# A change to a kernel

A Trainium2 kernel in Tile for eight cores. Each change is traced through the code before it is run; then its result is given, and at the end why.

## The inputs

From the reference program:

~~~python
kernel_name = 'mk_adj_ffn_d1_adj_r2_c822c0'
~~~

The reference program's inputs, by name, type and shape, before any split over the cores:

~~~text
x: bfloat16 [128, 128, 128]
adj: bfloat16 [128, 128, 128]
L0_gnn_W_rel: bfloat16 [128, 128]
L0_gnn_b_rel: bfloat16 [128]
L0_gnn_W_root: bfloat16 [128, 128]
L0_gnn_ln_gamma: bfloat16 [128]
L0_gnn_ln_beta: bfloat16 [128]
L0_ffn_Wg: bfloat16 [128, 8]
L0_ffn_bg: bfloat16 [8]
L0_ffn_W1: bfloat16 [8, 128, 256]
L0_ffn_b1: bfloat16 [8, 256]
L0_ffn_W2: bfloat16 [8, 256, 128]
L0_ffn_b2: bfloat16 [8, 128]
~~~

## The kernel

This version passes the check below. Lines that stand in the diff are not repeated here, as marked.

~~~python
from concourse import mybir
import concourse.bass as bass
from concourse.masks import make_identity
from concourse.libnrt import (
    PhysicalAddress,
    get_dma_mask_from_physical,
    logical_to_physical_core_id,
)
BF = mybir.dt.bfloat16
F32 = mybir.dt.float32
ALU = mybir.AluOpType
ACTF = mybir.ActivationFunctionType
ENG = mybir.EngineType
EPS = 1e-5
CADD = 0.25
BSC = 1.0 / (128 * CADD)
# ... lines 17 to 57 stand in the diff
class Plan:
    def __init__(self, slots):
        self.tasks, self.order, self.soft, self.slots = {}, [], [], slots
    def at(self, name, time):
        self.tasks[name] = dict(opts={}, fixed=time)
    def add(self, name, opts, fn, deps=(), alloc=None, free=None, lat=0, also=()):
        assert all(d in self.tasks for d in deps), (name, deps)
        self.tasks[name] = dict(opts=opts, fn=fn, deps=list(deps), alloc=alloc, free=free, lat=lat, also=dict(also))
        self.order.append(name)
    def link(self, a, b, w):
        self.soft.append((a, b, w))
    def run(self, filler):
        left = set(self.order)
        for item in ORDER.split():
            e, n = item.split(":")
            if n[0] == "~":
                filler(int(n[1:]))
                continue
            left.remove(n)
            t = self.tasks[n]
            if len(t["opts"]) > 1:
                t["fn"](e)
            else:
                t["fn"]()
        assert not left, left
def input_shard_spec():
    ax = ("core_a", "core_b", "hbm")
    return {"x": (ax, None, None), "adj": (ax, None, None)}
def kernel(tc, ins, outs):
    nc = tc.nc
    x, adj, out = ins["x"][:, :, :], ins["adj"][:, :, :], outs[0][:, :, :]
    from contextlib import ExitStack
    with ExitStack() as st:
        st.enter_context(tc.manual_schedule(engines={ENG.PE, ENG.Activation, ENG.DVE, ENG.Pool, ENG.SP}))
        const = st.enter_context(tc.sbuf_pool(name="const", bufs=1))
        work = st.enter_context(tc.sbuf_pool(name="work", bufs=5))
        xpool = st.enter_context(tc.sbuf_pool(name="xp", bufs=3))
        hpool = st.enter_context(tc.sbuf_pool(name="hp", bufs=4))
        pph = st.enter_context(tc.psum_pool(name="pph", bufs=2))
# ... lines 97 to 113 stand in the diff
        make_identity(nc, ident[:])
        warm = const.tile([128, 2], F32, name="warm")
        nc.vector.memset(warm[:], 0.0)
        nc.scalar.activation(warm[:, 0:1], warm[:, 1:2], ACTF.Gelu)
        mhalf = const.tile([128, 8], F32, name="mhalf")
# ... lines 119 to 125 stand in the diff
        cen = const.tile([128, 128], BF, name="cen")
        nc.vector.tensor_scalar(cen[:], ident[:], -1.0 / 128, None, op0=ALU.add)
        S = Plan({"pm": 3, "pph": 2, "ppo": 1, "hp": 4})
# ... lines 129 to 155 stand in the diff
        wc = const.tile([128, 256], BF, name="wc")
# ... lines 157 to 163 stand in the diff
        stage = {c: nc.dram_tensor(f"stage{c}", [SZ[c] * 128 * 128], BF, kind="Internal") for c in STAGED}
# ... lines 165 to 171 stand in the diff
            nc.tensor.matmul(p[:, 0:1], lhsT=rows[:, 0], rhs=one[:], start=True, stop=False)
            nc.tensor.matmul(p[:, 1:2], lhsT=rows[:, 1], rhs=one[:], start=False, stop=True)
        S.add("gbT", {PE: 120}, f, ["r0", "r1"], alloc="pm")
        S.add("gbf", {DVE: 67}, lambda: nc.vector.tensor_copy(gbf[:], P["gb"][:, 0:2]), ["gbT"], free="pm")
        S.add("wrg", {DVE: 196}, lambda: nc.vector.tensor_scalar(wrg[:], wr[:], gbf[:, 0:1], None, op0=ALU.mult), ["gbf", "wr0", "wr1"])
        S.add("bbc", {DVE: 163}, lambda: nc.vector.tensor_scalar(bbc[:], ones[:], gbf[:, 1:2], None, op0=ALU.mult), ["gbf"])
        def f():
# ... lines 179 to 185 stand in the diff
        def f():
            nc.gpsimd.memset(perm[:], 0.0)
            for b in range(2):
                for j in range(2):
                    nc.gpsimd.tensor_copy(perm[:, b, j, 64 * b:64 * b + 64], ident[:, j::2])
        S.add("perm", {POOL: 1400}, f, ["ident"])
# ... lines 192 to 212 stand in the diff
                nc.scalar.activation(dst[:, j], src[:, j], ACTF.Identity, scale=scale[:, j:j + 1], bias=bias[:, j:j + 1])
            else:
                engs[e].tensor_scalar(dst[:, j], src[:, j], scale[:, j:j + 1], bias[:, j:j + 1], op0=ALU.mult, op1=ALU.add)
        def front(c):
            n, X = SZ[c], f"{c}."
            xs, xc = xin[:, sl(c)], x1[:, sl(c)]
            W = lambda shape, dt, name: work.tile(shape, dt, name=name)
# ... lines 220 to 231 stand in the diff
                    nc.vector.bn_stats(t[a][:, q:q + 2].rearrange("p j s -> p (j s)"), src[:, q:q + 2].rearrange("p j d -> p d j"))
            S.add(X + "st1", {DVE: 170 * n}, lambda: stats(xs, "a"), [f"x{c}"])
            def f():
                t["vv"] = W([128, 2, n], F32, "vv")
                t["sc"] = W([128, 2, n], F32, "sc")
                nc.gpsimd.tensor_scalar(t["vv"][:, 0], t["a"][:, :, 2], (1.0 + EPS) / 128, EPS * EPS, op0=ALU.mult, op1=ALU.add)
                nc.gpsimd.tensor_tensor(t["sc"][:, 0], t["vv"][:, 0], mhalf[:, 0:n], op=ALU.pow)
            S.add(X + "pw2", {POOL: po2 + 230}, f, [X + "st1"])
            def f():
                nc.gpsimd.tensor_scalar(t["vv"][:, 1], t["a"][:, :, 2], 1.0 / 128, EPS, op0=ALU.mult, op1=ALU.add)
                nc.gpsimd.tensor_tensor(t["sc"][:, 1], t["vv"][:, 1], mhalf[:, 0:n], op=ALU.pow)
            S.add(X + "pw1", {POOL: po2 + 230}, f, [X + "pw2"])
            def f(e):
                t["sb"] = W([128, 2, n], F32, "sb")
                t["xh"] = W([128, n, 128], BF, "xh")
                engs[e].tensor_tensor(t["sb"][:, 0], t["a"][:, :, 1], t["sc"][:, 0], op=ALU.mult)
                engs[e].tensor_scalar(t["sb"][:, 0], t["sb"][:, 0], -1.0, CADD, op0=ALU.mult, op1=ALU.add)
            S.add(X + "sb0", {DVE: 250, POOL: 430}, f, [X + "pw2"])
            for j in range(n):
                S.add(X + f"xh{j}", {DVE: 223, POOL: 421, ACT: 400}, lambda e, j=j: lnrow(e, t["xh"], xs, j, t["sc"][:, 0], t["sb"][:, 0]), [X + "sb0"])
            def f(e):
                t["s1p"] = W([128, n], F32, "s1p")
                t["res"] = W([128, n, 128], F32, "res")
                engs[e].tensor_scalar(t["s1p"][:], t["sc"][:, 1], 1.0, None, op0=ALU.add)
                if e == DVE:
                    nc.vector.scalar_tensor_tensor(t["sb"][:, 1], t["a"][:, :, 1], -1.0, t["sc"][:, 1], op0=ALU.mult, op1=ALU.mult)
                else:
                    nc.gpsimd.tensor_tensor(t["sb"][:, 1], t["a"][:, :, 1], t["sc"][:, 1], op=ALU.mult)
                    nc.gpsimd.tensor_scalar(t["sb"][:, 1], t["sb"][:, 1], -1.0, None, op0=ALU.mult)
            S.add(X + "sb1", {DVE: 144, POOL: 560}, f, [X + "pw1", X + "sb0"])
            for j in range(n):
                S.add(X + f"res{j}", {POOL: 421, DVE: 256, ACT: 400}, lambda e, j=j: lnrow(e, t["res"], xs, j, t["s1p"], t["sb"][:, 1]), [X + "sb1"])
            for q in range((n + 1) // 2):
                w = min(2, n - 2 * q)
                def f(q=q, w=w):
                    if q == 0:
                        t["u"] = W([128, n, 2, 128], BF, "u")
                    p = t["pu", q] = pm.tile([128, 2, 2, 128], F32, name="pm")
# ... lines 270 to 276 stand in the diff
            def f():
                p = t["pb"] = pm.tile([128, n, 128], F32, name="pm")
                for j in range(n):
                    nc.tensor.matmul(p[:, j], lhsT=t["u"][:, j, 0], rhs=wc[:, 0:128], start=(j == 0), stop=False)
                    nc.tensor.matmul(p[:, j], lhsT=t["u"][:, j, 1], rhs=wc[:, 128:256], start=False, stop=(j == n - 1))
            S.add(X + "pb", {PE: 140 * n}, f, [X + f"u{q}" for q in range((n + 1) // 2)] + ["wc"], alloc="pm")
            S.add(X + "x1", {DVE: 66 + 134 * n}, lambda: nc.vector.scalar_tensor_tensor(xc, t["pb"][:], 0.0, t["res"][:], op0=ALU.max, op1=ALU.add),
                  [X + "pb"] + [X + f"res{j}" for j in range(n)], free="pm")
            S.add(X + "st2", {DVE: 170 * n + 60}, lambda: stats(xc, "b"), [X + "x1"])
            def f():
                t["ve"] = W([128, n], F32, "ve")
                t["rs"] = W([128, n], F32, "rs")
                nc.gpsimd.tensor_scalar(t["ve"][:], t["b"][:, :, 2], 1.0 / 128, EPS, op0=ALU.mult, op1=ALU.add)
                nc.gpsimd.tensor_tensor(t["rs"][:], t["ve"][:], mhalf[:, 0:n], op=ALU.pow)
            S.add(X + "pw3", {POOL: po2 + 230}, f, [X + "st2"])
            def f(e):
                t["rb"] = W([128, n], F32, "rb")
                t["xf"] = W([128, n, 128], BF, "xf")
                engs[e].tensor_tensor(t["rb"][:], t["b"][:, :, 1], t["rs"][:], op=ALU.mult)
                engs[e].tensor_scalar(t["rb"][:], t["rb"][:], -1.0, CADD, op0=ALU.mult, op1=ALU.add)
            S.add(X + "rb", {DVE: 250, POOL: 430}, f, [X + "pw3"])
            for j in range(n):
                S.add(X + f"xf{j}", {DVE: 256, POOL: 421, ACT: 400}, lambda e, j=j: lnrow(e, t["xf"], xc, j, t["rs"], t["rb"]), [X + "rb"])
            def f():
                p = t["pt"] = pm.tile([128, n, 128], BF, name="pm")
                for j in range(n):
                    nc.tensor.transpose(p[:, j], t["xf"][:, j], ident[:])
            S.add(X + "pt", {PE: 70 * n}, f, [X + f"xf{j}" for j in range(n)], alloc="pm")
            def f(e):
                t["xT"] = W([128, n, 128], BF, "xT")
                (nc.scalar.copy if e == ACT else nc.vector.tensor_copy)(t["xT"][:], t["pt"][:])
            S.add(X + "xT", {ACT: small, DVE: 66 * n + 66}, f, [X + "pt"], free="pm")
            def f():
                p = t["pg"] = pm.tile([128, n, 8], F32, name="pm")
                for j in range(n):
                    nc.tensor.matmul(p[:, j], lhsT=t["xT"][:, j], rhs=wgh[:], start=(j == 0), stop=False)
                    nc.tensor.matmul(p[:, j], lhsT=t["xT"][:, j], rhs=wgl[:], start=False, stop=(j == n - 1))
            S.add(X + "pg", {PE: 60 * n}, f, [X + "xT", "wgs"], alloc="pm")
            def f():
                t["sg"] = W([128, n, 8], F32, "sg")
                nc.vector.tensor_copy(t["sg"][:], t["pg"][:])
                t8 = W([128, n, 8], F32, "t8")
                for j in range(n):
                    nc.vector.max(t8[:, j], t["sg"][:, j])
                t["m"] = W([128, n, 8], BF, "m")
                nc.vector.tensor_tensor(t["m"][:], t["sg"][:], t8[:, :, 1:2].to_broadcast([128, n, 8]), op=ALU.is_ge)
            S.add(X + "m", {DVE: 77 * n + 400}, f, [X + "pg"], free="pm")
            def f():
                p = t["pmt"] = pm.tile([8, n, 128], BF, name="pm")
                for j in range(n):
                    nc.tensor.transpose(p[:, j], t["m"][:, j], ident[:])
            S.add(X + "pmt", {PE: 70 * n}, f, [X + "m"], alloc="pm")
            def f(e):
                t["mT"] = W([8, n, 128], BF, "mT")
                (nc.scalar.copy if e == ACT else nc.vector.tensor_copy)(t["mT"][:], t["pmt"][:])
            S.add(X + "mT", {DVE: 66 * n + 66, ACT: small}, f, [X + "pmt"], free="pm")
            if c in PE_MASK:
                for g in range(2):
                    def f(g=g):
                        if g == 0:
                            t["xe"] = xpool.tile([128, 8, n, 128], BF, name="xe")
                        p = t["pe", g] = pph.tile([128, 4, n, 128], F32, name="ph")
                        for e in range(4):
                            for j in range(n):
                                nc.tensor.matmul(
                                    p[:, e, j], lhsT=t["m"][:, j, 4 * g + e:4 * g + e + 1].to_broadcast([128, 128]), rhs=ident[:],
                                    start=(e % 2 == 0 and j == 0), stop=(e % 2 == 1 and j == n - 1),
                                )
                    S.add(X + f"pe{g}", {PE: 280 * n}, (lambda f: lambda: f())(f), [X + "m"] + ([X + f"pe{g - 1}"] if g else []), alloc="pph")
                    for e in range(0, 4, 2):
                        def f(e=e, g=g):
                            nc.vector.tensor_tensor(t["xe"][:, 4 * g + e:4 * g + e + 2], t["xT"][:].unsqueeze(1).to_broadcast([128, 2, n, 128]),
                                                    t["pe", g][:, e:e + 2], op=ALU.mult)
                        S.add(X + f"xe{(4 * g + e) // 2}", {DVE: 66 + 268 * n}, (lambda f: lambda: f())(f), [X + f"pe{g}"] + ([X + f"xe{2 * g}"] if e else []),
                              free="pph" if e == 2 else None)
            else:
                for e in range(8):
                    def f(e=e):
                        if "mbc" not in t:
                            t["mbc"] = xpool.tile([128, 8, n, 128], BF, name="mbc")
                            t["xe"] = xpool.tile([128, 8, n, 128], BF, name="xe")
                        nc.sync.dma_start(
                            out=t["mbc"][:, e].rearrange("p j t -> p (j t)"),
                            in_=t["mT"][e:e + 1].rearrange("p j t -> p (j t)").unsqueeze(1).to_broadcast([1, 128, n * 128]),
                        )
                    S.add(X + f"mb{e}", {SP: 555}, (lambda f: lambda: f())(f), [X + "mT"], lat=1600)
                for g in range(4):
                    def f(e, g=g):
                        engs[e].tensor_tensor(t["xe"][:, 2 * g:2 * g + 2], t["xT"][:].unsqueeze(1).to_broadcast([128, 2, n, 128]),
                                              t["mbc"][:, 2 * g:2 * g + 2], op=ALU.mult)
                    S.add(X + f"xe{g}", {DVE: 66 + 134 * n, POOL: 200 + 480 * n}, (lambda f: lambda e: f(e))(f), [X + f"mb{2 * g}", X + f"mb{2 * g + 1}"])
        def ffn(c):
            n, X = SZ[c], f"{c}."
            t = P[c]
# ... lines 371 to 391 stand in the diff
                S.add(X + f"G{e}", {ACT: 52 + 213 * n}, (lambda f: lambda: f())(f), [X + f"W1{e}"], alloc="hp", free="pph")
                def f(e=e):
# ... lines 394 to 405 stand in the diff
            S.add(X + "fin", {DVE: 66 + 134 * n},
                  lambda: nc.vector.tensor_tensor(outsb[:, sl(c)], t["po"][:], x1[:, sl(c)], op=ALU.add), [X + "W27"], free="ppo")
        orr = out.rearrange("(r b) n d -> n r b d", r=8)
        och = out.rearrange("(r b) n d -> r (b n d)", r=8)
        E = 128 * 128
        def store(c):
            nc.sync.dma_start(out=stage[c][:].rearrange("(b n d) -> n b d", n=128, d=128), in_=outsb[:, sl(c)])
        def send(cc, c):
            n = SZ[c]
            for arm in tc.SwitchCoreId([ENG.Pool, ENG.SP], n=256):
# ... lines 416 to 433 stand in the diff
                else:
                    to = PhysicalAddress.from_phys(pd)
                    if c in STAGED:
                        src = stage[c][:].rearrange("(p f) -> p f", p=128)
                    else:
                        src = outsb[:, sl(c)].rearrange("p j d -> p (j d)")
                    cc.remote_dma(
                        piece(r), src, remote_sem=cc.sems[c], pid=to.pnc, routing_id=to.rid,
                        dma_engine_mask=get_dma_mask_from_physical(arm.pa.phys, pd),
                    )
        for c in range(NCH):
            front(c)
        for c in range(NCH):
            ffn(c)
        seq = [(c, e) for c in range(NCH) for e in range(8)]
        for (c, e), (c2, e2) in zip(seq, seq[1:]):
            w = 1290 * SZ[c] // 4
# ... lines 451 to 471 stand in the diff
~~~

## The check

Each version is built for the chip and then run in the instruction-level simulator with its race detector on. The run must end, and the outputs must be finite and agree with the reference within bounds. A version can fail by a data race, a semaphore race, a deadlock, NaN or inf, wrong values, a read of memory that it has not written, or a refusal by the build. The simulator fills memory that was never written with NaN and refuses most reads of bytes that still belong to an earlier tile. Tile gives a tile its slot at its first write; tiles of one tag take their slots in the order in which the code first writes them, while other ready work may be reordered; a deadlock over slots is found when the kernel is built. The race detector takes semaphore waits and drains, with what follows from them, as order. Queue order serves between TensorE's matmuls and transposes, except in the row-tile case below; on another engine it does not order a compute instruction's write after an earlier compute instruction's read, whatever the distance. It also counts as data races, when nothing orders them, two engines on one PSUM bank and 32-partition quadrant, reads included; two matmuls from different row tiles of one tiling mode into one bank and quadrant; and two Pool instructions in which different Q7 cores both read or both write the same 16 partitions, the cores being counted from each operand's start partition. A wait on an engine's compute instruction covers its earlier compute instructions. Most reads of SBUF or PSUM bytes last written under another tensor's name are refused, padding included.

## Change 1, to the kernel above

~~~diff
--- before.py
+++ after.py
@@ -17,41 +17,41 @@
 NB = 16
 SZ = [2, 4, 4, 4, 2]
 ORDER = """
-POOL:perm DVE:0.st1 POOL:0.pw2 PE:~22 PE:gbT POOL:0.pw1 DVE:0.sb0 PE:~2 PE:0.at DVE:0.xh0 DVE:gbf ACT:0.xh1
-DVE:wrg DVE:0.adjT DVE:1.st1 POOL:0.sb1 PE:~4 PE:0.pu0 ACT:0.res0 POOL:0.res1 DVE:bbc POOL:1.pw2 ACT:0.u0 PE:~5
-PE:wcm ACT:wc POOL:1.pw1 PE:~8 PE:0.pb DVE:1.sb0 PE:1.at DVE:1.xh0 DVE:0.x1 ACT:1.xh1 PE:w1m3 DVE:1.adjT
-ACT:1.xh3 DVE:1.sb1 POOL:1.xh2 PE:1.pu0 DVE:1.res3 ACT:w1c3 PE:wgm DVE:0.st2 POOL:1.res0 ACT:1.u0 PE:~3
-PE:1.pu1 DVE:1.res2 POOL:1.res1 DVE:2.st1 POOL:0.pw3 PE:~2 PE:w1m1 ACT:1.u1 DVE:wgs PE:1.pb POOL:2.pw2 ACT:w1c1
-DVE:0.rb DVE:0.xf1 PE:2.at DVE:1.x1 ACT:0.xf0 PE:w1m0 ACT:2.adjT POOL:2.pw1 DVE:1.st2 PE:0.pt PE:w1m2 ACT:w1c0
-DVE:2.sb0 ACT:0.xT PE:3.at DVE:2.xh1 ACT:w1c2 PE:0.pg POOL:1.pw3 DVE:2.xh0 DVE:2.xh3 DVE:2.xh2 ACT:3.adjT PE:~5
-PE:2.pu0 DVE:0.m PE:~2 PE:2.pu1 ACT:2.u0 POOL:open DVE:3.st1 PE:4.at ACT:2.u1 PE:0.pe0 DVE:1.rb ACT:4.adjT
-PE:0.pe1 DVE:1.xf1 ACT:1.xf2 DVE:0.xe0 PE:0.pmt ACT:1.xf0 PE:2.pb POOL:1.xf3 DVE:0.xe2 ACT:0.mT POOL:3.pw2
-PE:1.pt DVE:0.xe3 PE:0.b2 ACT:1.xT DVE:0.xe1 PE:0.W10 POOL:3.sb0 PE:1.pg ACT:0.G0 DVE:2.sb1 POOL:3.pw1 PE:0.W11
-DVE:3.xh1 DVE:1.m ACT:2.res1 PE:0.W12 PE:0.W20 ACT:2.res3 DVE:3.xh0 PE:1.pmt ACT:0.G1 DVE:3.xh2 POOL:2.res2
-PE:3.pu0 DVE:2.res0 ACT:0.G2 DVE:1.mT POOL:3.xh3 PE:0.W13 PE:0.W21 DVE:3.sb1 ACT:3.u0 SP:1.mb1 DVE:3.res3
-PE:3.pu1 DVE:2.x1 POOL:3.res2 PE:0.W22 ACT:0.G3 SP:1.mb0 POOL:3.res1 PE:0.W14 DVE:3.res0 ACT:3.u1 PE:0.W15
-SP:1.mb2 DVE:2.st2 PE:0.W23 ACT:0.G4 PE:3.pb SP:1.mb6 ACT:0.G5 DVE:4.st1 POOL:2.pw3 PE:0.W16 SP:1.mb3 DVE:3.x1
-PE:0.W24 ACT:0.G6 PE:0.W25 SP:1.mb4 PE:0.W17 DVE:1.xe0 PE:0.W26 POOL:2.rb SP:1.mb7 ACT:0.G7 DVE:3.st2
-POOL:2.xf3 PE:1.W10 ACT:2.xf2 SP:1.mb5 POOL:2.xf0 PE:1.W11 DVE:2.xf1 ACT:1.G0 POOL:4.pw2 DVE:1.xe1 PE:2.pt
-PE:0.W27 DVE:2.xT ACT:1.G1 POOL:4.pw1 PE:1.W12 DVE:4.sb0 DVE:4.xh1 PE:2.pg DVE:1.xe2 ACT:1.G2 POOL:4.xh0
-PE:1.W13 DVE:2.m POOL:4.sb1 PE:4.pu0 ACT:1.G3 PE:1.W14 POOL:3.pw3 DVE:4.res1 DVE:4.res0 PE:2.pmt DVE:0.fin
-ACT:4.u0 PE:1.W15 DVE:2.mT SP:store0 DVE:3.rb PE:1.b2 SP:2.mb1 DVE:3.xf2 PE:4.pb ACT:3.xf1 DVE:1.xe3 POOL:3.xf3
-PE:1.W20 SP:2.mb0 ACT:3.xf0 DVE:4.x1 PE:1.W21 ACT:1.G5 SP:2.mb4 DVE:4.st2 PE:3.pt SP:2.mb3 DVE:4.x1b POOL:4.pw3
-PE:1.W22 ACT:1.G4 DVE:3.xT SP:2.mb5 PE:1.W16 DVE:2.xe0 POOL:4.rb SP:2.mb6 PE:3.pg ACT:1.G6 PE:1.W17 POOL:4.xf1
-SP:2.mb7 DVE:3.m POOL:4.xf0 PE:1.W23 SP:2.mb2 PE:4.pt ACT:1.G7 PE:1.W24 DVE:2.xe2 POOL:send0 PE:3.pmt DVE:4.xT
-PE:2.W10 DVE:3.mT PE:2.W11 DVE:2.xe3 ACT:2.G0 PE:1.W25 DVE:2.xe1 PE:1.W26 ACT:2.G1 PE:1.W27 PE:2.W12 DVE:1.fin
-SP:3.mb3 PE:2.W13 ACT:2.G2 SP:3.mb2 PE:2.b2 SP:3.mb1 PE:4.pg PE:2.W20 ACT:2.G3 DVE:4.m SP:3.mb0 PE:2.W14
-SP:3.mb7 PE:2.W21 ACT:2.G4 DVE:3.xe1 SP:3.mb6 PE:2.W15 SP:3.mb5 PE:2.W22 ACT:2.G5 DVE:3.xe0 PE:2.W16 SP:store1
-SP:3.mb4 PE:4.pmt PE:2.W23 ACT:2.G6 DVE:4.mT DVE:3.xe3 SP:4.mb6 PE:2.W24 PE:2.W17 SP:4.mb3 PE:3.W10 SP:4.mb5
-ACT:2.G7 DVE:3.xe2 PE:2.W25 SP:4.mb7 PE:2.W26 ACT:3.G0 POOL:send1 PE:2.W27 PE:3.W11 DVE:2.fin PE:3.W12 ACT:3.G1
-DVE:4.xe3 PE:3.b2 PE:3.W20 ACT:3.G2 PE:3.W13 PE:3.W21 SP:store2 ACT:3.G3 PE:3.W14 SP:4.mb0 PE:3.W22 SP:4.mb2
-ACT:3.G4 PE:3.W15 SP:4.mb1 PE:3.W23 SP:4.mb4 ACT:3.G5 PE:3.W16 POOL:send2 PE:3.W24 DVE:4.xe1 ACT:3.G6 PE:3.W17
-DVE:4.xe0 PE:3.W25 DVE:4.xe2 ACT:3.G7 PE:4.W10 PE:3.W26 ACT:4.G0 PE:3.W27 PE:4.W11 DVE:3.fin PE:4.W12 ACT:4.G1
-PE:4.b2 POOL:send3 ACT:4.G2 PE:4.W13 PE:4.W14 ACT:4.G3 PE:4.W20 PE:4.W21 ACT:4.G4 PE:4.W15 PE:4.W22 ACT:4.G5
-PE:4.W16 PE:4.W23 ACT:4.G6 PE:4.W17 PE:4.W24 ACT:4.G7 PE:4.W25 PE:4.W26 PE:4.W27 ACT:4.fin POOL:send4
+POOL:perm DVE:0.st1 POOL:0.pw2 PE:~25 PE:gbT POOL:0.pw1 DVE:0.sb0 DVE:0.xh0 DVE:gbf ACT:0.xh1 DVE:wrg DVE:bbc
+PE:~10 PE:0.pu0 DVE:0.sb1 DVE:1.st1 ACT:0.res0 POOL:0.res1 PE:wcm ACT:0.u0 POOL:1.pw2 ACT:wc PE:~9 PE:0.pb
+PE:~3 PE:w1b DVE:0.x1 POOL:1.sb0 PE:wgm DVE:0.st2 PE:w1m1 POOL:1.pw1 DVE:1.xh3 ACT:1.xh0 PE:w1m0 DVE:wgs
+ACT:w1c1 DVE:1.xh1 DVE:1.xh2 PE:1.pu0 DVE:2.st1 POOL:0.pw3 PE:1.pu1 ACT:1.u0 DVE:1.sb1 DVE:1.res1 ACT:1.u1
+POOL:2.pw2 DVE:1.res3 DVE:0.rb ACT:1.res2 PE:~17 PE:1.pb DVE:0.xf0 ACT:w1c0 DVE:1.res0 DVE:0.xf1 POOL:2.pw1
+DVE:2.sb0 PE:~6 PE:0.pt DVE:2.xh2 DVE:2.xh0 ACT:2.xh3 DVE:1.x1 ACT:2.xh1 ACT:0.xT PE:~16 PE:2.pu0 DVE:1.st2
+POOL:2.sb1 PE:0.pg PE:2.pu1 ACT:2.res2 POOL:2.res3 DVE:0.m POOL:1.pw3 ACT:2.u0 DVE:4.st1 ACT:2.res1 PE:~11
+PE:0.pmt PE:0.pe0 DVE:3.st1 ACT:2.u1 POOL:1.rb PE:0.pe1 ACT:0.mT DVE:0.xe0 ACT:2.res0 POOL:1.xf1 PE:0.b2
+PE:2.pb DVE:0.xe1 ACT:1.xf2 POOL:open ACT:1.xf0 DVE:0.xe2 PE:0.W10 ACT:1.xf3 ACT:0.G0 DVE:0.xe3 PE:1.pt
+POOL:3.pw2 PE:0.W11 DVE:2.x1 ACT:1.xT PE:0.W20 ACT:0.G1 PE:1.pg DVE:2.st2 PE:0.W12 POOL:3.sb0 PE:0.W13 ACT:0.G2
+DVE:1.m PE:0.W21 POOL:3.xh3 ACT:0.G3 POOL:2.pw3 PE:0.W14 DVE:3.xh0 PE:1.pmt DVE:3.xh1 ACT:3.xh2 PE:0.W15
+DVE:1.mT ACT:0.G4 PE:3.pu0 PE:3.pu1 POOL:4.pw2 SP:1.mb1 DVE:2.rb ACT:3.u0 PE:0.W16 DVE:2.xf0 PE:0.W22 SP:1.mb0
+ACT:0.G5 DVE:2.xf1 PE:0.W23 DVE:2.xf3 POOL:4.sb0 PE:0.W24 ACT:3.u1 DVE:2.xf2 SP:1.mb7 PE:0.W25 POOL:4.pw1
+DVE:4.xh1 PE:2.pt ACT:0.G6 DVE:4.xh0 SP:1.mb2 PE:3.pb DVE:2.xT POOL:3.pw1 SP:1.mb4 DVE:4.sb1 PE:0.W26
+DVE:4.res1 ACT:4.res0 PE:0.W17 DVE:1.xe0 SP:1.mb3 PE:2.pg ACT:0.G7 PE:4.pu0 SP:1.mb5 DVE:2.m POOL:3.sb1
+PE:1.W10 ACT:4.u0 SP:1.mb6 PE:0.W27 DVE:3.res2 POOL:3.res0 ACT:1.G0 PE:4.pb DVE:3.res3 POOL:3.res1 PE:2.pmt
+DVE:0.fin PE:1.W11 DVE:4.x1 SP:store0 DVE:4.x1b ACT:2.mT PE:1.b2 DVE:1.xe1 ACT:1.G1 PE:1.W20 SP:2.mb1 DVE:3.x1
+PE:1.W12 SP:2.mb7 DVE:3.x1b POOL:1.xe2 PE:1.W13 SP:2.mb6 ACT:1.G2 DVE:3.st2 PE:1.W21 SP:2.mb4 DVE:4.st2
+ACT:1.G3 POOL:3.pw3 SP:2.mb3 PE:1.W14 DVE:1.xe3 SP:2.mb2 PE:1.W22 ACT:1.G4 DVE:2.xe3 SP:2.mb0 PE:1.W23
+POOL:3.rb PE:1.W15 POOL:send0 DVE:3.xf1 ACT:3.xf3 POOL:4.pw3 DVE:3.xf2 PE:1.W24 DVE:3.xf0 ACT:1.G5 PE:3.pt
+DVE:2.xe1 POOL:4.rb PE:1.W16 DVE:4.xf0 POOL:4.xf1 ACT:3.xT PE:1.W17 DVE:2.xe0 ACT:1.G6 PE:3.pg PE:1.W25 DVE:3.m
+ACT:1.G7 PE:2.W10 SP:2.mb5 PE:3.pmt ACT:2.G0 PE:2.W11 DVE:3.mT PE:1.W26 SP:3.mb6 ACT:2.G1 PE:2.W12 SP:3.mb4
+PE:1.W27 DVE:2.xe2 SP:3.mb7 ACT:2.G2 PE:2.W13 SP:3.mb2 DVE:1.fin PE:4.pt PE:2.W14 SP:3.mb3 ACT:2.G3 DVE:4.xT
+PE:2.b2 SP:store1 PE:2.W20 SP:3.mb5 DVE:3.xe3 PE:2.W21 ACT:2.G4 SP:3.mb1 PE:2.W22 SP:3.mb0 DVE:3.xe1 PE:4.pg
+PE:2.W15 DVE:4.m PE:2.W16 ACT:2.G5 DVE:3.xe2 POOL:send1 PE:4.pmt PE:2.W23 DVE:4.mT ACT:2.G6 DVE:3.xe0 PE:2.W17
+PE:2.W24 ACT:2.G7 PE:2.W25 PE:3.W10 PE:2.W26 ACT:3.G0 SP:4.mb6 PE:2.W27 SP:4.mb1 PE:3.W11 DVE:2.fin SP:4.mb5
+PE:3.W12 ACT:3.G1 SP:4.mb3 PE:3.b2 SP:4.mb4 ACT:3.G2 PE:3.W13 SP:4.mb0 PE:3.W20 ACT:3.G3 SP:store2 PE:3.W14
+SP:4.mb2 PE:3.W21 SP:4.mb7 ACT:3.G4 DVE:4.xe2 PE:3.W15 DVE:4.xe0 PE:3.W22 ACT:3.G5 PE:3.W16 DVE:4.xe1
+POOL:send2 PE:3.W23 DVE:4.xe3 ACT:3.G6 PE:3.W17 PE:3.W24 ACT:3.G7 PE:3.W25 PE:4.W10 PE:4.W11 ACT:4.G0 PE:3.W26
+ACT:4.G1 PE:4.W12 PE:3.W27 ACT:4.G2 PE:4.W13 ACT:3.fin PE:4.W14 ACT:4.G4 PE:4.b2 POOL:send3 PE:4.W20 PE:4.W21
+ACT:4.G3 PE:4.W15 PE:4.W22 ACT:4.G5 PE:4.W16 PE:4.W23 ACT:4.G6 PE:4.W17 PE:4.W24 ACT:4.G7 PE:4.W25 PE:4.W26
+PE:4.W27 ACT:4.fin POOL:send4
 """
 STAGED = tuple(range(len(SZ) - 2))
-PERM = (len(SZ) - 1,)
+PERM = (len(SZ) - 2, len(SZ) - 1)
 PE_MASK = (0,)
 OFF = [sum(SZ[:i]) for i in range(len(SZ))]
 NCH = len(SZ)
@@ -97,17 +97,15 @@
         ppo = st.enter_context(tc.psum_pool(name="ppo", bufs=1))
         pm = st.enter_context(tc.psum_pool(name="pm", bufs=3))
         xin = const.tile([128, NB, 128], BF, name="xin")
-        adjn = const.tile([128, NB, 128], BF, name="adjn")
         wr = const.tile([128, 256], BF, name="wr")
         rows = const.tile([1, 3, 128], BF, name="rows")
         w1raw = const.tile([128, 8, 256], BF, name="w1raw")
-        b1row = const.tile([1, 2048], BF, name="b1row")
+        b1row = const.tile([97, 512], BF, name="b1row")
         w2 = const.tile([128, 8, 256], BF, name="w2")
         wg = const.tile([128, 8], BF, name="wg")
         bgrow = const.tile([1, 8], BF, name="bgrow")
         b2 = const.tile([8, 128], BF, name="b2")
         xr = x.rearrange("b n d -> n b d")
-        ar = adj.rearrange("b n d -> n b d")
         def sl(c):
             return slice(OFF[c], OFF[c] + SZ[c])
         ident = const.tile([128, 128], BF, name="ident")
@@ -119,7 +117,7 @@
         nc.vector.memset(mhalf[:], -0.5)
         one = const.tile([1, 1], BF, name="one")
         nc.vector.memset(one[:], 1.0)
-        bsc = const.tile([1, 128], BF, name="bsc")
+        bsc = const.tile([97, 128], BF, name="bsc")
         nc.vector.memset(bsc[:], BSC)
         ones = const.tile([128, 128], BF, name="ones")
         nc.vector.memset(ones[:], BSC)
@@ -129,27 +127,28 @@
         def load(name, dst, src, time, eng=nc.sync):
             eng.dma_start(out=dst, in_=src)
             S.at(name, time)
+        adjT = const.tile([128, NB, 128], BF, name="adjT")
+        def load_adj(name, lo, hi, time):
+            nc.sync.dma_start_transpose(out=adjT[:, lo:hi].rearrange("p b n -> p (b n)"), in_=adj[lo:hi].rearrange("b n d -> (b n) d"))
+            S.at(name, time)
         load("x0", xin[:, sl(0)], xr[:, sl(0)], 2300)
-        load("wr0", wr[:, 0:128], ins["L0_gnn_W_rel"][:, :], 2700)
-        load("r0", rows[:, 0], ins["L0_gnn_ln_gamma"][:].unsqueeze(0), 2800)
-        load("wr1", wr[:, 128:256], ins["L0_gnn_W_root"][:, :], 3300)
+        load("r0", rows[:, 0], ins["L0_gnn_ln_gamma"][:].unsqueeze(0), 2700, nc.scalar)
+        load("wr0", wr[:, 0:128], ins["L0_gnn_W_rel"][:, :], 3300, nc.scalar)
+        load("wr1", wr[:, 128:256], ins["L0_gnn_W_root"][:, :], 3800, nc.scalar)
         load("r1", rows[:, 1], ins["L0_gnn_ln_beta"][:].unsqueeze(0), 3400, nc.gpsimd)
         load("r2", rows[:, 2], ins["L0_gnn_b_rel"][:].unsqueeze(0), 3400, nc.gpsimd)
-        load("a0", adjn[:, sl(0)], ar[:, sl(0)], 4000)
-        load("x1", xin[:, sl(1)], xr[:, sl(1)], 4700)
-        load("w1", w1raw[:], ins["L0_ffn_W1"][:, :, :].rearrange("e d h -> d e h"), 6300)
-        load("a1", adjn[:, sl(1)], ar[:, sl(1)], 7000)
-        load("b1", b1row[:], ins["L0_ffn_b1"][:, :].rearrange("e h -> (e h)").unsqueeze(0), 7000)
+        load_adj("aA", 0, OFF[2], 4300)
+        load("x1", xin[:, sl(1)], xr[:, sl(1)], 4800)
+        load("w1", w1raw[:], ins["L0_ffn_W1"][:, :, :].rearrange("e d h -> d e h"), 6600)
+        load("b1", b1row[0:97:32], ins["L0_ffn_b1"][:, :].rearrange("(q e) h -> q (e h)", q=4), 6700)
         load("wg", wg[:], ins["L0_ffn_Wg"][:, :], 7000)
         load("bg", bgrow[:], ins["L0_ffn_bg"][:].unsqueeze(0), 7000)
         load("x2", xin[:, sl(2)], xr[:, sl(2)], 7800)
-        load("w2", w2[:], ins["L0_ffn_W2"][:, :, :].rearrange("e (p two) d -> p e (two d)", two=2), 9400)
-        load("b2", b2[:], ins["L0_ffn_b2"][:, :], 9400)
-        load("a2", adjn[:, sl(2)], ar[:, sl(2)], 10200)
-        load("x3", xin[:, sl(3)], xr[:, sl(3)], 11000)
-        load("a3", adjn[:, sl(3)], ar[:, sl(3)], 11800)
-        load("x4", xin[:, sl(4)], xr[:, sl(4)], 12200)
-        load("a4", adjn[:, sl(4)], ar[:, sl(4)], 12600)
+        load_adj("aB", OFF[2], NB, 9600)
+        load("w2", w2[:], ins["L0_ffn_W2"][:, :, :].rearrange("e (p two) d -> p e (two d)", two=2), 11300)
+        load("b2", b2[:], ins["L0_ffn_b2"][:, :], 11300)
+        for c in range(3, NCH):
+            load(f"x{c}", xin[:, sl(c)], xr[:, sl(c)], 11500 + 400 * c)
         gbf = const.tile([128, 2], F32, name="gbf")
         wrg = const.tile([128, 256], BF, name="wrg")
         bbc = const.tile([128, 128], BF, name="bbc")
@@ -157,7 +156,6 @@
         wgh = const.tile([128, 8], BF, name="wgh")
         wgl = const.tile([128, 8], BF, name="wgl")
         w1c = const.tile([128, 8, 256], BF, name="w1c")
-        adjT = const.tile([128, NB, 128], BF, name="adjT")
         x1 = const.tile([128, NB, 128], F32, name="x1")
         outsb = const.tile([128, NB, 128], BF, name="outsb")
         big = const.tile([128, 8, NB * 128], BF, name="big")
@@ -165,7 +163,7 @@
         S.at("ident", 550)
         S.at("cen", 800)
         PE, ACT, DVE, POOL, SP = "PE", "ACT", "DVE", "POOL", "SP"
-        copy = {ACT: nc.scalar.copy, DVE: nc.vector.tensor_copy}
+        copy = {ACT: nc.scalar.copy, DVE: nc.vector.tensor_copy, POOL: nc.gpsimd.tensor_copy}
         P = {}
         def f():
             P["gb"] = p = pm.tile([128, 512], F32, name="pm")
@@ -179,7 +177,7 @@
             P["wc"] = p = pm.tile([128, 512], F32, name="pm")
             nc.tensor.matmul(p[:, 0:256], lhsT=cen[:], rhs=wrg[:], start=True, stop=False)
             nc.tensor.matmul(p[:, 0:256], lhsT=bbc[:], rhs=wr[:], start=False, stop=False)
-            nc.tensor.matmul(p[:, 128:256], lhsT=bsc[:], rhs=rows[:, 2], start=False, stop=True)
+            nc.tensor.matmul(p[:, 128:256], lhsT=bsc[0:1], rhs=rows[:, 2], start=False, stop=True)
         S.add("wcm", {PE: 540}, f, ["wrg", "bbc", "cen", "r2"], alloc="pm")
         S.add("wc", {ACT: 264, DVE: 330}, lambda e: copy[e](wc[:], P["wc"][:, 0:256]), ["wcm"], free="pm")
         perm = const.tile([128, 2, 2, 128], BF, name="perm")
@@ -192,21 +190,26 @@
         def f():
             P["wg"] = p = pm.tile([128, 512], F32, name="pm")
             nc.tensor.matmul(p[:, 0:8], lhsT=cen[:], rhs=wg[:], start=True, stop=False)
-            nc.tensor.matmul(p[:, 0:8], lhsT=bsc[:], rhs=bgrow[:], start=False, stop=True)
+            nc.tensor.matmul(p[:, 0:8], lhsT=bsc[0:1], rhs=bgrow[:], start=False, stop=True)
         S.add("wgm", {PE: 120}, f, ["wg", "bg", "cen"], alloc="pm")
         def f():
             nc.vector.tensor_copy(wgh[:], P["wg"][:, 0:8])
             nc.vector.tensor_tensor(wgl[:], P["wg"][:, 0:8], wgh[:], op=ALU.subtract)
         S.add("wgs", {DVE: 200}, f, ["wgm"], free="pm")
-        def w1prep(q):
-            def f():
-                P["w1", q] = p = pm.tile([128, 512], F32, name="pm")
-                nc.tensor.matmul(p[:], lhsT=cen[:], rhs=w1raw[:, 2 * q:2 * q + 2, :], start=True, stop=False)
-                nc.tensor.matmul(p[:], lhsT=bsc[:], rhs=b1row[:, q * 512:(q + 1) * 512], start=False, stop=True)
-            S.add(f"w1m{q}", {PE: 640}, f, ["w1", "b1", "cen"], alloc="pm")
-            S.add(f"w1c{q}", {ACT: 478, DVE: 602}, lambda e: copy[e](w1c[:, 2 * q:2 * q + 2, :], P["w1", q][:]), [f"w1m{q}"], free="pm")
-        for q in range(4):
-            w1prep(q)
+        def f():
+            for g in range(2):
+                P["w1", g] = pph.tile([128, 2, 512], F32, name="ph")
+            for q in range(4):
+                nc.tensor.matmul(P["w1", q // 2][:, q % 2], lhsT=bsc[32 * q:32 * q + 1], rhs=b1row[32 * q:32 * q + 1], start=True, stop=False)
+        S.add("w1b", {PE: 300}, f, ["b1"], alloc="pph")
+        def w1prep(g):
+            def f():
+                for q in range(2 * g, 2 * g + 2):
+                    nc.tensor.matmul(P["w1", g][:, q % 2], lhsT=cen[:], rhs=w1raw[:, 2 * q:2 * q + 2, :], start=False, stop=True)
+            S.add(f"w1m{g}", {PE: 540}, f, ["w1", "cen", "w1b"], alloc="pph" if g else None)
+            S.add(f"w1c{g}", {ACT: 910, DVE: 1135}, lambda e: copy[e](w1c[:, 4 * g:4 * g + 4, :], P["w1", g][:].rearrange("p q (e h) -> p (q e) h", e=2)), [f"w1m{g}"], free="pph")
+        for g in range(2):
+            w1prep(g)
         engs = {DVE: nc.vector, POOL: nc.gpsimd}
         def lnrow(e, dst, src, j, scale, bias):
             if e == ACT:
@@ -220,12 +223,6 @@
             small = 50 + 107 * n
             po2 = 345 + 160 * n
             t = P[c] = {}
-            def f():
-                p = P[X + "at"] = pm.tile([128, n, 128], BF, name="pm")
-                for j in range(n):
-                    nc.tensor.transpose(p[:, j], adjn[:, OFF[c] + j], ident[:])
-            S.add(X + "at", {PE: 70 * n}, f, [f"a{c}", "ident"], alloc="pm")
-            S.add(X + "adjT", {ACT: small, DVE: 66 * n + 66}, lambda e: copy[e](adjT[:, sl(c)], P[X + "at"][:]), [X + "at"], free="pm")
             def stats(src, a):
                 t[a] = W([128, n, 3], F32, a + "s6")
                 for q in range(0, n, 2):
@@ -270,7 +267,7 @@
                     for j in range(w):
                         nc.tensor.matmul(p[:, j, 0], lhsT=t["xh"][:, 2 * q + j], rhs=adjT[:, OFF[c] + 2 * q + j], start=(j == 0), stop=False)
                         nc.tensor.matmul(p[:, j, 1], lhsT=t["xh"][:, 2 * q + j], rhs=ident[:], start=False, stop=(j == w - 1))
-                S.add(X + f"pu{q}", {PE: 140 * w}, (lambda f: lambda: f())(f), [X + f"xh{2 * q + j}" for j in range(w)] + [X + "adjT"] + ([X + f"pu{q - 1}"] if q else []), alloc="pm")
+                S.add(X + f"pu{q}", {PE: 140 * w}, (lambda f: lambda: f())(f), [X + f"xh{2 * q + j}" for j in range(w)] + ["aA" if c < 2 else "aB"] + ([X + f"pu{q - 1}"] if q else []), alloc="pm")
                 def g(e, q=q, w=w):
                     (nc.scalar.copy if e == ACT else nc.vector.tensor_copy)(t["u"][:, 2 * q:2 * q + w], t["pu", q][:, 0:w])
                 S.add(X + f"u{q}", {ACT: 50 + 214 * w, DVE: 66 + 268 * w}, (lambda g: lambda e: g(e))(g), [X + f"pu{q}"], free="pm")
@@ -371,21 +368,21 @@
             def f():
                 t["po"] = ppo.tile([128, n, 128], F32, name="po")
                 for j in range(n):
-                    lhsT = t["mT"][:].rearrange("p b (m two) -> p b m two", two=2)[:, :, :, j] if c in PERM else t["mT"][:, j]
+                    lhsT = t["mT"][:].rearrange("p b (m two) -> p b m two", two=2)[:, j // 2 * 2:j // 2 * 2 + 2, :, j % 2] if c in PERM else t["mT"][:, j]
                     nc.tensor.matmul(t["po"][:, j], lhsT=lhsT, rhs=b2[:], start=(j == 0), stop=False)
                     if c in PERM:
                         for b in range(2):
-                            nc.tensor.matmul(t["po"][:, j], lhsT=perm[:, b, j], rhs=t["x1b"][:, b], start=False, stop=False)
+                            nc.tensor.matmul(t["po"][:, j], lhsT=perm[:, b, j % 2], rhs=t["x1b"][:, j // 2 * 2 + b], start=False, stop=False)
             if c in PERM:
-                t["x1b"] = const.tile([128, 2, 128], BF, name="x1b")
-                S.add(X + "x1b", {ACT: 270, DVE: 200}, lambda e: copy[e](t["x1b"][:], x1[:, sl(c)]), [X + "x1"])
+                t["x1b"] = const.tile([128, n, 128], BF, name=f"x1b{c}")
+                S.add(X + "x1b", {ACT: 50 + 107 * n, DVE: 100 + 67 * n, POOL: 140 + 240 * n}, lambda e: copy[e](t["x1b"][:], x1[:, sl(c)]), [X + "x1"])
             S.add(X + "b2", {PE: (210 if c in PERM else 70) * n}, f, [X + "mT", "b2"] + ([X + "x1b", "perm"] if c in PERM else []) + ([f"{c - 1}.fin"] if c else []), alloc="ppo")
             for e in range(8):
                 def f(e=e):
                     ph = t["ph", e] = pph.tile([128, 2, 512], F32, name="ph")
                     for k in range(2):
                         nc.tensor.matmul(ph[:, k, 0:n * 128], lhsT=w1c[:, e, k::2], rhs=t["xe"][:, e], start=True, stop=True)
-                S.add(X + f"W1{e}", {PE: 132 * n}, (lambda f: lambda: f())(f), [X + f"xe{e // 2}", f"w1c{e // 2}"] + ([X + f"W1{e - 1}"] if e else [f"{c - 1}.W17"] if c else []), alloc="pph")
+                S.add(X + f"W1{e}", {PE: 136 * n}, (lambda f: lambda: f())(f), [X + f"xe{e // 2}", f"w1c{e // 4}"] + ([X + f"W1{e - 1}"] if e else [f"{c - 1}.W17"] if c else []), alloc="pph")
                 def f(e=e):
                     t["h", e] = hpool.tile([128, 2, n * 128], BF, name="h")
                     nc.scalar.activation(t["h", e][:], t["ph", e][:, :, 0:n * 128], ACTF.Gelu)
@@ -394,12 +391,12 @@
                     for k in range(2):
                         hk = t["h", e][:, k]
                         for j in range(n):
-                            lhsT = hk.rearrange("p (b m two) -> p b m two", b=2, two=2)[:, :, :, j] if c in PERM else hk[:, j * 128:(j + 1) * 128]
+                            lhsT = hk.rearrange("p (b m two) -> p b m two", b=n, two=2)[:, j // 2 * 2:j // 2 * 2 + 2, :, j % 2] if c in PERM else hk[:, j * 128:(j + 1) * 128]
                             nc.tensor.matmul(
                                 t["po"][:, j], lhsT=lhsT, rhs=w2[:, e, k * 128:(k + 1) * 128],
                                 start=False, stop=(e == 7 and k == 1 and j == n - 1),
                             )
-                S.add(X + f"W2{e}", {PE: 132 * n}, (lambda f: lambda: f())(f), [X + f"G{e}", X + (f"W2{e - 1}" if e else "b2"), "w2"], free="hp")
+                S.add(X + f"W2{e}", {PE: 136 * n}, (lambda f: lambda: f())(f), [X + f"G{e}", X + (f"W2{e - 1}" if e else "b2"), "w2"], free="hp")
             if c in PERM:
                 S.add(X + "fin", {ACT: 50 + 107 * n, DVE: 66 + 134 * n}, lambda e: copy[e](outsb[:, sl(c)], t["po"][:]), [X + "W27"], free="ppo")
                 return
@@ -416,18 +413,25 @@
                 r = arm.logical % 8
                 pd = logical_to_physical_core_id(arm.logical - r, arm.node_id_4 & 1, trn_type="TRN2")
                 piece = lambda q: big[:, q, OFF[c] * 128:(OFF[c] + n) * 128]
+                def pairs(rs, q):
+                    o = och[rs, (OFF[c] + q) * E:(OFF[c] + q + 2) * E]
+                    return o.rearrange("(p f) -> p f", p=128) if rs == 0 else o.rearrange("r (p f) -> p r f", p=128)
                 if r == 0:
                     if c == 0:
                         cc.wait_entry_barrier(synchronizes=[big[:]])
                     if c in PERM:
-                        nc.sync.dma_start(out=och[0, OFF[c] * E:(OFF[c] + n) * E].rearrange("(p f) -> p f", p=128), in_=outsb[:, sl(c)].rearrange("p j d -> p (j d)"))
+                        for q in range(0, n, 2):
+                            nc.sync.dma_start(out=pairs(0, q), in_=outsb[:, OFF[c] + q:OFF[c] + q + 2].rearrange("p j d -> p (j d)"))
                     else:
                         nc.sync.dma_start(out=orr[:, 0, sl(c)], in_=outsb[:, sl(c)])
                     cc.wait_inc(cc.sems[c], 3 * 16 + 4 * 8, acquire=[piece(slice(1, 8))])
-                    if c in STAGED + PERM:
+                    if c in STAGED:
                         nc.sync.dma_start(
                             out=och[1:8, OFF[c] * E:(OFF[c] + n) * E].rearrange("r (p f) -> p r f", p=128), in_=piece(slice(1, 8)),
                         )
+                    elif c in PERM:
+                        for q in range(0, n, 2):
+                            nc.sync.dma_start(out=pairs(slice(1, 8), q), in_=big[:, 1:8, (OFF[c] + q) * 128:(OFF[c] + q + 2) * 128])
                     else:
                         for j in range(n):
                             nc.sync.dma_start(out=orr[:, 1:8, OFF[c] + j], in_=big[:, 1:8, (OFF[c] + j) * 128:(OFF[c] + j + 1) * 128])
@@ -451,21 +455,23 @@
             S.link(f"{c}.W1{e}", f"{c2}.W1{e2}", w)
             S.link(f"{c}.W2{e}", f"{c2}.W2{e2}", w)
         box = {}
+        probe = const.tile([1, 1], BF, name="probe")
         cm = tc.collective(replica_groups=[list(range(8))], shared_outs=[big[:]], sems=NCH)
         def enter():
+            nc.gpsimd.tensor_copy(probe[:], adjT[0:1, NB - 1, 0:1])
             box["cc"] = cm.__enter__()
-        S.add("open", {POOL: 1600}, enter, ["0.pw3"])
+        S.add("open", {POOL: 1600}, enter, ["0.pw3", "aA", "aB", "1.pw3"])
         for c in range(NCH):
             if c in STAGED:
                 S.add(f"store{c}", {SP: 400}, (lambda c: lambda: store(c))(c), [f"{c}.fin"], lat=2500)
             S.add(f"send{c}", {POOL: 300}, (lambda c: lambda: send(box["cc"], c))(c),
                   [f"{c}.fin", "open"] + ([f"send{c - 1}"] if c else []) + ([f"store{c}"] if c in STAGED else []),
-                  also={SP: 3500 if c in STAGED else 2500 + 400 * SZ[c]}, lat=6000 if c == NCH - 1 else 0)
+                  also={SP: 3500 if c in STAGED else 2800 + 200 * SZ[c]}, lat=6000 if c == NCH - 1 else 0)
         wm = {}
         def filler(k):
             if "p" not in wm:
-                wm["p"] = pph.tile([128, 2, 512], F32, name="ph")
+                wm["p"] = ppo.tile([128, 4, 128], F32, name="po")
             for _ in range(k):
-                nc.tensor.matmul(wm["p"][:, 0, 0:128], lhsT=ones[:], rhs=ones[:], start=True, stop=True)
+                nc.tensor.matmul(wm["p"][:, 0], lhsT=ones[:], rhs=ones[:], start=True, stop=True)
         S.run(filler)
         cm.__exit__(None, None, None)
~~~

### Trace

**Step 1, the hunks in order.**
- ORDER is rewritten; PERM becomes chunks (3, 4).
- `adjn` and `ar` go. `b1row` becomes [97, 512], `bsc` becomes [97, 128].
- `load_adj` transposes adj by DMA into `adjT`, moved up, as "aA" (blocks 0:6) and "aB" (6:16). Some loads move to `nc.scalar`.
- `copy` gains POOL. `wcm` and `wgm` use `bsc[0:1]`.
- W1 preparation becomes `w1b`, `w1m0/1` and `w1c0/1`, in tag "ph" instead of "pm".
- `at`/`adjT` tasks go; `pu` depends on aA or aB.
- `b2`, `W2` and `x1b` are generalised to n=4.
- `send` writes PERM chunks in pairs.
- A `probe` copy precedes `cm.__enter__()`; the filler moves to tag "po".

**Step 2, the adjacency.** Formerly block b was loaded as [n, b, d] and PE-transposed, giving `adjT[d, b, n] = adj[b, n, d]`. Now the input is `(b n) d`, 768x128 for aA and 1280x128 for aB, and the output is `p (b n)`, so `adjT[d, b, n]` holds the same element. The destination is SBUF on all 128 partitions; the dtype is 2-byte, since the earlier sync load into a BF tile could not cast. The Trainium skill's DMA page confines the plain transpose to SP/ACT and corrupts two transposing streams in flight; both calls are on `nc.sync`, one stream.

**Step 3, can a transpose meet remote traffic?** The hang concerns transposes beside remote writes. `enter` first runs `nc.gpsimd.tensor_copy(probe[:], adjT[0:1, NB - 1, 0:1])`, which needs aB. aA is not read there, and DMA completion is not FIFO. However 0.pw3 and 1.pw3 stand before `open` on POOL and descend from 0.pu0 and 1.pu*, which read aA's blocks. Both are landed before entry. `probe` is written at partition 0 and read by nobody.

**Step 4, `w1b`.** `b1row[0:97:32]` receives `(q e) h -> q (e h)` with q=4: 2·256 = 512 values on partitions 0, 32, 64, 96. Those are the only rows read. `bsc` is memset on all 97 rows. The matmuls start at partitions 32q, legal row positions by the TensorE page. Is there a row-tile collision? q=0 writes tile 0 bank 0, q=1 tile 0 bank 1, q=2 tile 1 bank 0, q=3 tile 1 bank 1: four banks, one row tile each. `w1m` then uses all 128 rows, a different tiling mode, so the check's "of one tiling mode" clause does not apply. Later "ph" users (pe, W1) have K=128 as well.

**Step 5, its accumulation.** `start=True` in `w1b` clears only its own bank. `w1m` adds with `start=False`. The order inverts (bias first, then cen), the sum does not. `w1c` reads [128, 2, 512] as `(q e) h`, q stride 512 and e stride 256, so [128, 4, 256] is regular and lands in experts 4g..4g+3. W1 depends on `w1c{e // 4}`, matching.

**Step 6, PSUM space and "po".** ph 2×2 banks, po 1, pm 3: eight. The filler tile is 4·128 fp32, one bank. The last filler is `PE:~11`, ahead of `PE:0.b2`, so the single po slot comes free. Later, 1.b2 follows 0.fin, 2.b2 follows 1.fin, 3.b2 follows 2.fin, 4.b2 follows 3.fin in the text.

**Step 7, the "ph" slots.** `w1b` takes both; w1c1 and w1c0 precede pe0. Live after that: pe0, pe1; 0.W10 follows xe1 (pe0 freed); 0.W11 follows xe3. Middle: 1.W12 and 1.W13 live, G2 and G3 before W14. Last: 4.W13 and 4.W14 live, G4 runs before G3, then W15. Never above two.

**Step 8, "pm" slots.** First trips: gbT freed by gbf, 0.pu0 by 0.u0, wcm by wc. Middle: 2.pu0, 0.pg, 2.pu1 make three; 0.m and 2.u0 free two before 0.pmt. Then 4.pb: live are 3.pb only, as 2.m and 4.u0 came before. If slots rotated strictly, 4.pb would wait for 3.x1, which follows 4.x1 on DVE and thus 4.pb: a cycle. Do they rotate? In the old ORDER 1.pmt stands three allocations after 2.pb, and 2.x1 comes on DVE after 1.mT, which needs 1.pmt; rotation would deadlock that passing version. So slots come from a free pool, and 4.pb then 2.pmt reach three live at most. 4.x1 follows and frees one.

**Step 9, "hp", "xe", "mbc".** 4.G0, G1, G2, G4 are four h tiles, with 3.W26 and 3.W27 ahead of them in time; W20 and W21 precede G3. 3.xe3 follows 0.W17 and 4.xe2 follows 1.W17. 4.mb6 follows all four 1.xe. The work pool has five slots for five chunks.

**Step 10, is ORDER complete?** Counting chunks 0 to 4 finds every xh, res, u, xf, mb, xe, W1, G, W2, both x1b, three stores and five sends; no `at`, `adjT` or `w1m2/3` remains. Text order respects the dependencies throughout, for example 3.res1 before 3.x1, so a linear execution exists and no cycle can form.

**Step 11, PERM for chunk 3.** For j=3 lhsT takes batches 2:4, token parity 1: output partition b·64+m is token 2m+1 of batch 2+b. `perm[:, b, 1]` with `x1b[:, 2 + b]` adds the same token. hk uses `b=n`, the same slice. All share the po bank; only j=0's first matmul starts. `x1b` is named per chunk and written by 3.x1b and 4.x1b before b2.

**Step 12, the output.** `pairs(0, q)` gives address p·256+f from batch OFF+q: p=b·64+m yields batch b, tokens 2m and 2m+1, with f = two·128+d, agreeing with `outsb[:, OFF+q:OFF+q+2]`. For peers, `big[:, 1:8, ...]` is [128, 7, 256] against `p r f`. `slice(1, 8) == 0` is False, so the right branch is taken. Chunk 3's peers send `outsb` as `p (j d)`, which is unchanged; the count 3·16+4·8 keeps its senders. SP blocking in `send0` waits only on peers, which do not wait for core 0's SP later work.

**Step 13, weighing.** No fault follows from the printed lines. SBUF falls, since `adjn` leaves. The riskiest new access is the bias matmul at row tiles 32 to 96; `P["w1", q // 2][:, q % 2]` closes it by giving each row tile its own bank. The remaining doubt lies in the builder's acceptance of partition 96 and of the large transpose. The forecast is a pass.

Verdict before the run: it passes the check (chance of passing: 82 in 100).

### Result

The version passed the check.

## Why change 1 passed

A near version deadlocked:

~~~text
concourse.bass_interp.DeadlockException: Deadlock detected!
Tile ph_281 (needed by I-284, InstMatmult from kernel.py::203) is waiting for a slot of tag 'ph' (without tag= or offset=, a tile's tag is its name) of pool 'pph' (bufs=2); all of that tag's slots are held by ph_188, ph_280.
If the tiles on a line above must be live at the same time, raise bufs= for their tag or give some of them another tag.
Core 0, ins I-285, InstMatmult from kernel.py::203 deadlocked waiting for instruction I-284, InstMatmult from kernel.py::203 to start in instruction I-285
[cut]
~~~

From that version to this one:

~~~diff
--- before.py
+++ after.py
@@ -471,7 +471,7 @@
         def filler(k):
             if "p" not in wm:
-                wm["p"] = pph.tile([128, 2, 512], F32, name="ph")
+                wm["p"] = ppo.tile([128, 4, 128], F32, name="po")
             for _ in range(k):
-                nc.tensor.matmul(wm["p"][:, 0, 0:128], lhsT=ones[:], rhs=ones[:], start=True, stop=True)
+                nc.tensor.matmul(wm["p"][:, 0], lhsT=ones[:], rhs=ones[:], start=True, stop=True)
         S.run(filler)
         cm.__exit__(None, None, None)
~~~

The deciding place is PSUM tag `ph`. `w1b` creates both tiles (`P["w1", g] = pph.tile([128, 2, 512], F32, name="ph")`) and writes both before `w1c0` or `w1c1` frees one, so it needs both slots of `bufs=2`.

The filler writes one tile over and over, and ORDER puts `PE:~17`, `~6`, `~16` and `~11` after `PE:w1b`. A filler tile in `ph` would therefore stay live across `w1b`.

The near version had exactly that. Its message says `ph_281` finds the slots held by `ph_188` and `ph_280`: the filler's tile, the only `ph` tile first written before `w1b` in ORDER, and the first `w1b` tile, with I-284 the q=2 matmul that first writes the second. The filler's release stands behind `w1b` in PE order, which closes the cycle. The build stopped there, so no program reached a chip.

Here `wm["p"] = ppo.tile([128, 4, 128], F32, name="po")` keeps the filler out of `ph`. The single `po` slot suffices because the last filler, `PE:~11`, precedes `PE:0.b2`, the next writer of `po`.

The rule comes from the message: a first write waits while every slot of its tag is held. The code supplies the lifetimes.

The trace in hindsight. The forecast was right. Steps 6 and 7 together decide it, though neither says that a filler in `ph` would block `w1b`, and step 13 names the row tiles as riskiest instead.

Step 10 is false: "so a linear execution exists and no cycle can form". The near version differs only in the filler's lines, so it has the same ORDER, and it deadlocked over slots.

Step 9 is false: "3.W26 and 3.W27 ahead of them in time". ORDER has `ACT:4.G0` before `PE:3.W26` and `ACT:4.G1` before `PE:3.W27`. Recounted, live `h` tiles are 3, 3, 3, then 4 at `4.G4`, so four slots hold.

Step 12's sender count rests on what each `cc.remote_dma` adds to the semaphore, which the printed lines do not show. What holds SP in `send0` is the DMA that reads `piece(slice(1, 8))`, since `cc.wait_inc` itself executes nothing and holds no engine. The pass settles the doubts about partition 96 and the large transpose for the checker.

To carry over. When a change makes one task hold every slot of a tag at once, look for any longer-lived tile of that tag, such as a warm-up filler written both before and after the task. An issue order that respects the data dependencies does not exclude a slot cycle.
